# A change to a kernel

A Trainium2 kernel in raw Bass. Each change is traced through the code before it is run; then its result is given, and at the end why.

## The inputs

From the reference program:

~~~python
kernel_name = 'mk_decoder_postln_d1_seqx_r4_9a6dfa'
~~~

The reference program's inputs, by name, type and shape:

~~~text
x: float32 [16, 256, 512]
ctx_2048: float32 [16, 256, 512]
L0_attn_Wq: float32 [512, 512]
L0_attn_bq: float32 [512]
L0_attn_Bq: float32 [16, 512]
L0_attn_Aq: float32 [512, 16]
L0_attn_Wk: float32 [512, 512]
L0_attn_bk: float32 [512]
L0_attn_Bk: float32 [16, 512]
L0_attn_Ak: float32 [512, 16]
L0_attn_Wv: float32 [512, 512]
L0_attn_bv: float32 [512]
L0_attn_Bv: float32 [16, 512]
L0_attn_Av: float32 [512, 16]
L0_attn_Wo: float32 [512, 512]
L0_attn_bo: float32 [512]
L0_attn_Bo: float32 [16, 512]
L0_attn_Ao: float32 [512, 16]
L0_xattn_decay: float32 [1, 16, 1]
L0_ffn_w1: float32 [2048, 512]
L0_ffn_b1: float32 [2048]
L0_ffn_ln_g: float32 [2048]
L0_ffn_ln_b: float32 [2048]
L0_ffn_w2: float32 [512, 2048]
L0_ffn_b2: float32 [512]
~~~

## The kernel

This version passes the check below. Parts that the changes do not touch are left out, as marked.

~~~python
from contextlib import ExitStack
import numpy as np
import concourse.bass as bass
from concourse import mybir
F32 = mybir.dt.float32
F32R = mybir.dt.float32r
BF16 = mybir.dt.bfloat16
I16 = mybir.dt.int16
FP8 = mybir.dt.float8e4
ACT = mybir.ActivationFunctionType
ALU = mybir.AluOpType
AX_X = mybir.AxisListType.X
P = 128
NB = 16
T = 256
NT = T // P
D = 512
KC = D // P
HEADS = 16
HD = D // HEADS
GH = P // HD
NG = HEADS // GH
RANK = 16
LORA_SCALE = 8.0 / RANK
SM_SCALE = float(HD) ** -0.5
INNER = 2048
FC = INNER // P
FW = 512
NF = INNER // FW
EPS = 1e-5
QMAX = 127.0
SCAN_SCALE = 2.0 ** -48
SCAN_EPS = EPS * SCAN_SCALE * SCAN_SCALE
STATE_MAX = 1e16
VAR_LIMIT = float(np.finfo(np.float32).max) / D * SCAN_SCALE * SCAN_SCALE
ROUND = 12582912.0
INT_BIAS = 16384.0
NPART = 3
NROW = NPART * NPART
NROWS = 3
LAST_LAG = 3
def decoder_kernel(nc, x, xT, ctxT, W, Bm, At, bq, bk, bv, bo, decay, w1T, b1, ln_g, ln_b, w2T, b2, out):
    b1_scratch = nc.dram_tensor("b1_scratch", (NPART, INNER), BF16, kind="Internal").ap()
    with ExitStack() as ctx:
        def sb(name, shape, dt):
            return ctx.enter_context(nc.sbuf_tensor(name, shape, dt))
        w_hi = {n: sb(f"w{n}_hi", [P, KC, D], F32R) for n in "qkvo"}
        w_lo = {n: sb(f"w{n}_lo", [P, KC, D], F32R) for n in "qkvo"}
        w1 = sb("w1", [P, KC, INNER], FP8)
        w2 = sb("w2", [P, FC, D], FP8)
        g_tile = sb("g_tile", [P, INNER], F32)
        b_tile = sb("b_tile", [P, INNER], F32)
        b1_rows = sb("b1_rows", [NROW, INNER], BF16)
        bo_tile = sb("bo_tile", [P, D], F32)
        b2_tile = sb("b2_tile", [P, D], F32)
# ... lines 56 to 59 left out
        decay_col = sb("decay_col", [P, KC], F32)
# ... lines 61 to 83 left out
        rows = [sb(f"rows{i}", [P, NT, D], F32) for i in range(NROWS)]
        ctx_sb = sb("ctx_sb", [P, KC, T], F32)
# ... lines 86 to 91 left out
        b1_parts = sb("b1_parts", [P, NPART, FC], BF16)
# ... lines 93 to 100 left out
        wave = ctx.enter_context(nc.psum_tensor("wave", [P, GH, FW], F32))
        bank = [wave[:, i, :] for i in range(GH)]
        bank += [ctx.enter_context(nc.psum_tensor(f"bank{i}", [P, FW], F32))[:, :] for i in range(GH, 8)]
        sems = {}
        def sem(name):
            sems[name] = ctx.enter_context(nc.semaphore(name))
            return sems[name]
        u_const = sem("u_const")
        u_gain = sem("u_gain")
        u_w = {n: sem(f"u_w{n}") for n in "qkvo"}
        u_lora = sem("u_lora")
        u_pool = sem("u_pool")
        u_merge = sem("u_merge")
        u_merged = sem("u_merged")
        u_hi = sem("u_hi")
        u_lo = sem("u_lo")
        u_fold = sem("u_fold")
        u_bo = sem("u_bo")
        u_b1 = sem("u_b1")
        u_b1_out = sem("u_b1_out")
        u_b1_in = sem("u_b1_in")
        u_ffw = [sem(f"u_ffw{i}") for i in range(2 * NT)]
        u_abs = sem("u_abs")
        u_tot = sem("u_tot")
        u_scale = sem("u_scale")
        u_mul = sem("u_mul")
        u_tern = sem("u_tern")
        PE, AC, DV, PO, SP = "pe", "act", "dve", "pool", "sp"
# ... lines 129 to 148 left out
        S = {n: sem(n) for _, n, _ in table}
        def wait(eng, name, b, k):
            if b * per[name] + k > 0:
                eng.wait_ge(S[name], b * per[name] + k)
        def alive(j, lag):
            return 0 <= j - lag < NB
        def batches(body):
            for j in range(NB + LAST_LAG):
                body(j)
        def h_of(b, q):
            return h[NT * (b % 2) + q]
        def rows_of(b):
            return rows[b % NROWS]
# ... lines 162 to 166 left out
        users += [("f", u, 1, "silu_done", u + 1) for u in range(8)]
        bank_no = {u[:2]: 6 + i % 2 for i, u in enumerate(users)}
        def bank_of(name, index):
            return bank[bank_no[name, index]]
        X_MAX, X_AX, X_INV, X_SC, X_MUL, X_DEQ, X_IDEQ, X_R1, X_R2, X_VR, X_MS, X_RMS = range(12)
        R_VE, R_STD, R_USED, R_NB = range(4)
        Z_MAX, Z_AX, Z_INV, Z_SC, Z_MUL, Z_DEQ, Z_RMS = range(7)
        H_SUM, H_NMEAN, H_VS, H_VE, H_RSTD, H_NB, H_ZSS, H_ZMS = range(8)
        def lora(m):
            t = (*rows, ctx_sb)[m][0:RANK, :, :].rearrange("p a b -> p (a b)")
            return t[:, 0:D], t[:, D:2 * D]
        staged = {n: h[i][:, :] for i, n in enumerate("qkvo")}
        def flat(t):
            return t.rearrange("p a b -> p (a b)")
        def merge_bank(m, kc):
            return bank[(4 if m == 1 else 0) + kc]
        block = ctx.enter_context(nc.Block())
        @block.sync
        def _(sp):
            for n in "qkvo":
                sp.dma_start(staged[n], flat(W[n])).then_inc(u_w[n], 16)
            sp.dma_start(bias_qk[:, 0, :], bq).then_inc(u_const, 16)
            sp.dma_start(bias_qk[:, 1, :], bk).then_inc(u_const, 16)
            sp.dma_start(bv_col[:, :], bv).then_inc(u_const, 16)
            for r in range(GH):
                sp.dma_start(decay_col[r * HD:(r + 1) * HD, :],
                             decay[r:r + 1, :].to_broadcast([HD, KC])).then_inc(u_const, 16)
            sp.dma_start(bo_tile[:, :], bo.to_broadcast([P, D])).then_inc(u_const, 16)
            sp.dma_start(b2_tile[:, :], b2.to_broadcast([P, D])).then_inc(u_const, 16)
            sp.dma_start(b1_cols[:, 0, :], b1).then_inc(u_const, 16)
            sp.dma_start(g_tile[:, :], ln_g.to_broadcast([P, INNER])).then_inc(u_gain, 16)
            sp.dma_start(b_tile[:, :], ln_b.to_broadcast([P, INNER])).then_inc(u_gain, 16)
            sp.wait_ge(u_b1, 5)
            for k in range(NPART):
                sp.dma_start(b1_scratch[k].rearrange("(p f) -> p f", p=P),
                             b1_parts[:, k, :]).then_inc(u_b1_out, 16)
            sp.wait_ge(u_b1_out, 16 * NPART)
            for k in range(NPART):
                sp.dma_start(b1_rows[k * NPART:(k + 1) * NPART, :], b1_scratch).then_inc(u_b1_in, 16)
            def ffn_chunk(n):
                src = w1T[:, n, :] if n < 4 else flat(w2T[:, 4 * (n - 4):4 * (n - 3), :])
                if n < 3:
                    sp.wait_ge(u_lo, n + 1)
                elif n == 3:
                    sp.wait_ge(u_lo, 4)
                    sp.wait_ge(u_bo, 1)
                else:
                    sp.wait_ge(u_tern, n - 3)
                sp.dma_start(h[n % 4][:, :], src).then_inc(u_ffw[n % 4], 16)
            for n in range(4):
                ffn_chunk(n)
            def load_xT(b):
                wait(sp, "x_lo", b - 1, 1)
                sp.dma_start(xT_in[:, :, :], xT[b]).then_inc(S["xT_loaded"], 16)
            def load_ctx(b):
                wait(sp, "rT_ready", b - 1, 2)
                if b == 0:
                    sp.wait_ge(u_merge, 4)
                sp.dma_start(ctx_sb[:, :, :], ctxT[b]).then_inc(S["ctx_loaded"], 16)
            def load_rows(b):
                wait(sp, "out_stored", b - NROWS, 32)
                sp.dma_start(rows_of(b)[:, :, :],
                             x[b].rearrange("(q p) d -> p q d", p=P)).then_inc(S["x_loaded"], 16)
            def store_out(b, q):
                wait(sp, "norm3", b, q + 1)
                sp.dma_start(out[b, q * P:(q + 1) * P, :], rows_of(b)[:, q, :]).then_inc(S["out_stored"], 16)
            def body(j):
                if alive(j, -1):
                    load_xT(j + 1)
                if alive(j, 3):
                    store_out(j - 3, 0)
                if j == 0:
                    load_ctx(0)
                    load_rows(0)
                    for n in range(4, 8):
                        ffn_chunk(n)
                else:
                    if alive(j, 0):
                        load_ctx(j)
                    if alive(j, 3):
                        store_out(j - 3, 1)
                    if alive(j, 0):
                        load_rows(j)
            batches(body)
            wait(sp, "out_stored", NB - 1, 32)
        @block.gpsimd
        def _(po):
            po.memset(ident[:, :], 0.0).then_inc(u_pool, 1)
            po.memset(ones[:, :], 1.0).then_inc(u_pool, 1)
            po.memset(neg_half[:, :], -0.5).then_inc(u_pool, 1)
            po.memset(neg_round[:, :], -ROUND).then_inc(u_pool, 1)
            po.wait_ge(u_pool, 1)
            po.affine_select(out=ident[:, :], in_=ident[:, :], compare_op=ALU.not_equal, fill=1.0, base=0,
                             pattern=[[-1, P]], channel_multiplier=1).then_inc(u_pool, 1)
            po.wait_ge(u_pool, 5)
            po.tensor_copy(ident_bf[:, :], ident[:, :]).then_inc(u_pool, 1)
            po.memset(ones_wide[:, :], 1.0).then_inc(u_pool, 1)
            po.memset(shift[:, :, :, :].rearrange("p t j r -> p (t j r)"), 0.0).then_inc(u_pool, 1)
            po.memset(neg_int[:, :], -INT_BIAS).then_inc(u_pool, 1)
            def x_lo(b):
                wait(po, "x_hi", b, 1)
                wait(po, "qk_ready", b - 1, 4)
                wait(po, "v_ready", b - 1, 2)
                po.tensor_tensor(flat(xT_lo[:, :, :]), flat(xT_in[:, :, :]), flat(xT_hi[:, :, :].bitcast(F32)),
                                 ALU.subtract).then_inc(S["x_lo"], 1)
            def attn_split(b, c):
                wait(po, "attn_done", b, c + 1)
                if c == 0:
                    wait(po, "o_ready", b - 1, 2)
                po.tensor_scalar(attn_hi[:, c, :], attn[:, :], 1.0, 0.0, ALU.mult,
                                 ALU.add).then_inc(S["attn_split"], 1)
                wait(po, "attn_split", b, 2 * c + 1)
                po.tensor_tensor(attn_lo[:, c, :], attn[:, :], attn_hi[:, c, :].bitcast(F32),
                                 ALU.subtract).then_inc(S["attn_split"], 1)
            def inverse_std1(b):
                r = rstd[:, 0, :, :]
                wait(po, "ln1", b, 6)
                po.tensor_scalar(r[:, R_VE, :], mean_var[:, 0, :, 1], 1.0, EPS, ALU.mult,
                                 ALU.add).then_inc(S["rstd1"], 1)
                wait(po, "rstd1", b, 1)
                po.tensor_tensor(r[:, R_USED, :], r[:, R_VE, :], neg_half[:, :], ALU.pow).then_inc(S["rstd1"], 1)
                wait(po, "rstd1", b, 2)
                for q in range(NT):
                    last = po.tensor_scalar(r[:, R_NB, q:q + 1], mean_var[:, 0, q, 0:1], r[:, R_USED, q:q + 1],
                                            -1.0, ALU.mult, ALU.mult)
                last.then_inc(S["rstd1"], 1)
            def inverse_std2(b):
                r = rstd[:, 1, :, :]
                var = mean_var[:, 1, :, 1]
                wait(po, "ln2", b, 6)
                po.tensor_scalar(r[:, R_VE, :], var, 1.0, SCAN_EPS, ALU.mult, ALU.add).then_inc(S["rstd2"], 1)
                wait(po, "rstd2", b, 1)
                po.tensor_tensor(r[:, R_STD, :], r[:, R_VE, :], neg_half[:, :], ALU.pow).then_inc(S["rstd2"], 1)
                wait(po, "rstd2", b, 2)
                for q in range(NT):
                    last = po.tensor_scalar(r[:, R_USED, q:q + 1], var[:, q:q + 1], VAR_LIMIT,
                                            r[:, R_STD, q:q + 1], ALU.is_le, ALU.mult)
                last.then_inc(S["rstd2"], 1)
                wait(po, "rstd2", b, 3)
                for q in range(NT):
                    last = po.tensor_scalar(r[:, R_NB, q:q + 1], mean_var[:, 1, q, 0:1], r[:, R_USED, q:q + 1],
                                            -1.0, ALU.mult, ALU.mult)
                last.then_inc(S["rstd2"], 1)
            def inverse_std3(b, q):
                r = rstd[:, 2, :, q:q + 1]
                wait(po, "ln3", b, 3 * (q + 1))
                po.tensor_scalar(r[:, R_VE, :], mean_var[:, 2, q, 1:2], 1.0, EPS, ALU.mult,
                                 ALU.add).then_inc(S["rstd3"], 1)
                wait(po, "rstd3", b, 3 * q + 1)
                po.tensor_tensor(r[:, R_USED, :], r[:, R_VE, :], neg_half[:, 0:1], ALU.pow).then_inc(S["rstd3"], 1)
# ... lines 317 to 319 left out
            def res1(b):
                wait(po, "x_loaded", b, 16)
                for q in range(NT):
                    po.tensor_tensor(rows_of(b)[:, q, :], rows_of(b)[:, q, :], bo_tile[:, :],
                                     ALU.add).then_inc(S["res1"], 1)
            def res2(b):
                for q in range(NT):
                    wait(po, "x_quant", b, 6 + q)
                    po.tensor_tensor(rows_of(b)[:, q, :], rows_of(b)[:, q, :], b2_tile[:, :],
                                     ALU.add).then_inc(S["res2"], 1)
            def x_rms(b):
                r = rstd[:, 1, R_USED, :]
# ... lines 332 to 337 left out
                po.tensor_scalar(qx[:, X_VR, :], qx[:, X_MS, :], 1.0, EPS, ALU.mult,
                                 ALU.add).then_inc(S["x_rms"], 1)
                wait(po, "x_rms", b, 3)
                po.tensor_tensor(qx[:, X_RMS, :], qx[:, X_VR, :], neg_half[:, :], ALU.pow).then_inc(S["x_rms"], 1)
            def neg_mean(b, q):
                wait(po, "gelu_done", b, q + 1)
                po.tensor_scalar(fs[:, q, H_NMEAN:H_NMEAN + 1], fs[:, q, H_SUM:H_SUM + 1], -1.0 / INNER, 0.0,
                                 ALU.mult, ALU.add).then_inc(S["h_stat"], 1)
            def h_rstd(b, q):
                f = fs[:, q, :]
                wait(po, "h_var", b, q + 1)
                po.tensor_scalar(f[:, H_VE:H_VE + 1], f[:, H_VS:H_VS + 1], 1.0 / INNER, EPS, ALU.mult,
                                 ALU.add).then_inc(S["h_stat"], 1)
                wait(po, "h_stat", b, 3 + 3 * q)
                po.tensor_tensor(f[:, H_RSTD:H_RSTD + 1], f[:, H_VE:H_VE + 1], neg_half[:, 0:1],
# ... lines 353 to 356 left out
            def g_mul(b, q):
                wait(po, "h_normed", b, q + 1)
                po.tensor_tensor(h_of(b, q)[:, :], h_of(b, q)[:, :], g_tile[:, :], ALU.mult).then_inc(S["g_mul"], 1)
            def z_rms(b, q):
                f = fs[:, q, :]
                wait(po, "z_squared", b, q + 1)
                wait(po, "z_quant", b - 1, 6 * q + 4)
                po.tensor_scalar(f[:, H_ZMS:H_ZMS + 1], f[:, H_ZSS:H_ZSS + 1], 1.0 / INNER, EPS, ALU.mult,
                                 ALU.add).then_inc(S["z_rms"], 1)
                wait(po, "z_rms", b, 2 * q + 1)
                po.tensor_tensor(fz[:, q, Z_RMS:Z_RMS + 1], f[:, H_ZMS:H_ZMS + 1], neg_half[:, 0:1],
                                 ALU.pow).then_inc(S["z_rms"], 1)
            po.wait_ge(u_pool, 9)
            x_lo(0)
            po.wait_ge(u_bo, 1)
            po.wait_ge(u_const, 16 * 10)
            po.wait_ge(u_gain, 16 * 2)
            def body(j):
                if alive(j, 1):
                    res1(j - 1)
                if alive(j, 2):
                    neg_mean(j - 2, 0)
                    neg_mean(j - 2, 1)
                if alive(j, 3):
                    inverse_std3(j - 3, 0)
                if alive(j, 2):
                    h_rstd(j - 2, 0)
                    g_mul(j - 2, 0)
                if alive(j, 0):
                    attn_split(j, 0)
                if alive(j, 2):
                    h_rstd(j - 2, 1)
                if alive(j, 1):
                    inverse_std1(j - 1)
                if alive(j, -1):
                    x_lo(j + 1)
                if alive(j, 0):
                    attn_split(j, 1)
                if alive(j, 2):
                    g_mul(j - 2, 1)
                if alive(j, 3):
                    inverse_std3(j - 3, 1)
                if alive(j, 1):
                    inverse_std2(j - 1)
                    x_rms(j - 1)
                if alive(j, 2):
                    z_rms(j - 2, 0)
                if alive(j, 0):
                    attn_split(j, 2)
                if alive(j, 1):
                    res2(j - 1)
                if alive(j, 2):
                    z_rms(j - 2, 1)
                if alive(j, 0):
                    attn_split(j, 3)
            batches(body)
        @block.scalar
        def _(ac):
            def weight_hi(m, n):
                ac.wait_ge(u_merged, KC * (m + 1))
                ac.activation(flat(w_hi[n][:, :, :]), staged[n], ACT.Identity).then_inc(u_hi, 1)
            def probs_of(b, c):
                wait(ac, "shifted_ready", b, c + 1)
                wait(ac, "pv_ready", b, c)
                for kt in range(NT):
                    ac.activation(probs[:, kt, :, :], wave[:, :, kt * T:(kt + 1) * T], ACT.Exp,
                                  scale=SM_SCALE).then_inc(S["probs_ready"], 1)
            def x_hi(b):
                wait(ac, "xT_loaded", b, 16)
                wait(ac, "qk_ready", b - 1, 4)
                wait(ac, "v_ready", b - 1, 2)
                ac.activation(flat(xT_hi[:, :, :]), flat(xT_in[:, :, :]), ACT.Identity).then_inc(S["x_hi"], 1)
            def qk_hi(b, c):
                wait(ac, "qk_ready", b, c + 1)
                wait(ac, "shifted_ready", b, c - 1)
                for i in range(2):
                    ac.activation(qk_parts[c % 2][:, 1 + i, :], bank[5][:, i * T:(i + 1) * T], ACT.Identity,
                                  bias=bias_qk[:, i, c:c + 1]).then_inc(S["qk_hi"], 1)
            def shiftT(b, c):
                wait(ac, "shiftT_ready", b, c + 1)
                wait(ac, "shifted_ready", b, c)
                ac.activation(shift_rows[:, :], bank[0][:, 0:T], ACT.Identity).then_inc(S["shiftT_stored"], 1)
            def v_store(b, q):
                wait(ac, "pv_ready", b - 2, 4)
                wait(ac, "v_ready", b, q + 1)
                ac.activation(v_sb[b % 2][:, q, :], bank_of("v", q), ACT.Identity).then_inc(S["v_stored"], 1)
            def ctx_square(b):
                wait(ac, "ctx_loaded", b, 16)
                ac.activation(flat(ctx_sb[:, :, :]), flat(ctx_sb[:, :, :]), ACT.Square,
                              scale=SCAN_SCALE ** 0.5).then_inc(S["ctx_squared"], 1)
            def normalise(ln, b, q):
                r = rstd[:, ln - 1, :, q:q + 1]
                wait(ac, f"rstd{ln}", b, 3 * (q + 1) if ln == 3 else per[f"rstd{ln}"])
                ac.activation(rows_of(b)[:, q, :], rows_of(b)[:, q, :], ACT.Identity, scale=r[:, R_USED, :],
                              bias=r[:, R_NB, :]).then_inc(S[f"norm{ln}"], 1)
# ... lines 452 to 466 left out
            def gelu(b, q):
                wait(ac, "silu_done", b, NF * (q + 1))
                wait(ac, "h_stat", b - 1, 2 + 3 * (q + 1))
                ac.activation(h_of(b, q)[:, :], h_of(b, q)[:, :], ACT.Gelu,
                              accum_out=fs[:, q, H_SUM:H_SUM + 1]).then_inc(S["gelu_done"], 1)
            def h_var(b, q):
                wait(ac, "h_stat", b, q + 1)
                if q == 0:
                    wait(ac, "z_squared", b - 1, 2)
                else:
                    wait(ac, "h_var", b, 1)
                ac.activation(junk[:, :], h_of(b, q)[:, :], ACT.Square, bias=fs[:, q, H_NMEAN:H_NMEAN + 1],
                              accum_out=fs[:, q, H_VS:H_VS + 1]).then_inc(S["h_var"], 1)
            def h_norm(b, q):
                wait(ac, "h_stat", b, 5 + 3 * q)
                ac.activation(h_of(b, q)[:, :], h_of(b, q)[:, :], ACT.Identity, scale=fs[:, q, H_RSTD:H_RSTD + 1],
                              bias=fs[:, q, H_NB:H_NB + 1]).then_inc(S["h_normed"], 1)
# ... lines 484 to 498 left out
            def ternary_store(n):
                dst = w1[:, n, :] if n < 4 else flat(w2[:, 4 * (n - 4):4 * (n - 3), :])
                ac.wait_ge(u_mul, 2 * n + 2)
                ac.activation(dst, h[n % 4][:, :], ACT.Identity, bias=neg_round[:, :],
                              saturate=False).then_inc(u_tern, 1)
            def weight_sums(n):
                ac.wait_ge(u_ffw[n % 4], 16 * (n // 4 + 1))
                if n:
                    ac.wait_ge(u_abs, n)
                ac.activation(junk[:, :], h[n % 4][:, :], ACT.Abs, accum_out=w_abs[:, n:n + 1]).then_inc(u_abs, 1)
            for r in range(4):
                lora_B, lora_A = lora(r)
                ac.dma_start(lora_B, Bm["qkvo"[r]]).then_inc(u_lora, 16)
                ac.dma_start(lora_A, At["qkvo"[r]]).then_inc(u_lora, 16)
            ac.dma_start(xT_in[:, :, :], xT[0]).then_inc(S["xT_loaded"], 16)
            x_hi(0)
            for m, n in enumerate("qkv"):
                weight_hi(m, n)
            ac.wait_ge(u_const, 16 * 10)
            qk_hi(0, 0)
            qk_hi(0, 1)
            weight_hi(3, "o")
            v_store(0, 0)
            v_store(0, 1)
            shiftT(0, 0)
            def body(j):
                if alive(j, 0):
                    probs_of(j, 0)
                if alive(j, 2):
                    h_var(j - 2, 0)
                if alive(j, 0):
                    qk_hi(j, 2)
                if alive(j, 2):
                    h_norm(j - 2, 0)
                    h_var(j - 2, 1)
                if j < 2:
                    weight_sums(4 * j + 0)
                    weight_sums(4 * j + 1)
# ... lines 537 to 604 left out
        def _(dv):
            def merge(m, n):
                dv.wait_ge(u_w[n], 16)
                dv.wait_ge(u_merge, m + 1)
                for kc in range(KC):
                    w = staged[n][:, kc * D:(kc + 1) * D]
                    dv.scalar_tensor_tensor(w, merge_bank(m, kc)[:, :], LORA_SCALE, w, ALU.mult,
                                            ALU.add).then_inc(u_merged, 1)
            def weight_lo(m, n):
                dv.wait_ge(u_hi, m + 1)
                dv.tensor_tensor(flat(w_lo[n][:, :, :]), staged[n], flat(w_hi[n][:, :, :].bitcast(F32)),
                                 ALU.subtract).then_inc(u_lo, 1)
            def maxima(b, c):
                wait(dv, "scores_ready", b, c + 1)
                wait(dv, "shiftT_ready", b, c)
                dv.tensor_reduce(shift[:, :, :, 0].rearrange("p t j -> p j t"),
                                 wave[:, :, :].rearrange("p j (t k) -> p j t k", t=NT), axis=AX_X,
                                 op=ALU.max, negate=True).then_inc(S["max_done"], 1)
            def qk_lo(b, c):
                wait(dv, "qk_hi", b, 2 * (c + 1))
                for i in range(2):
                    parts = qk_parts[c % 2]
                    dv.scalar_tensor_tensor(parts[:, 3 * i, :], bank[5][:, i * T:(i + 1) * T],
                                            bias_qk[:, i, c:c + 1], parts[:, 1 + i, :].bitcast(F32), ALU.add,
                                            ALU.subtract).then_inc(S["qk_lo"], 1)
# ... lines 630 to 667 left out
            def quantise_x(b):
                def f(k):
                    return qx[:, k, :]
                step = [0]
                def done(ins):
                    step[0] += 1
                    ins.then_inc(S["x_quant"], 1)
                    wait(dv, "x_quant", b, step[0])
# ... lines 676 to 685 left out
                for q in range(NT):
                    step[0] += 1
                    dv.tensor_scalar(x_round[:, q, :], rows_of(b)[:, q, :], qx[:, X_MUL, q:q + 1], ROUND + INT_BIAS,
                                     ALU.mult, ALU.add).then_inc(S["x_quant"], 1)
                done(dv.tensor_scalar(f(X_DEQ), f(X_INV), w_mean[:, 0:1], None, ALU.mult))
                done(dv.reciprocal(f(X_IDEQ), f(X_DEQ)))
# ... lines 692 to 699 left out
            def z_add(b, q):
                wait(dv, "g_mul", b, q + 1)
                dv.tensor_tensor(h_of(b, q)[:, :], h_of(b, q)[:, :], b_tile[:, :], ALU.add).then_inc(S["z_added"], 1)
            def z_max(b, q):
                wait(dv, "z_added", b, 2 * q + 1)
                dv.tensor_reduce(fz[:, q, Z_MAX:Z_MAX + 1], h_of(b, q)[:, :], axis=AX_X, op=ALU.max,
                                 apply_absolute_value=True).then_inc(S["z_added"], 1)
            def quantise_z(b, q):
                def f(k):
                    return fz[:, q, k:k + 1]
                step = [6 * q]
                def done(ins):
                    step[0] += 1
                    ins.then_inc(S["z_quant"], 1)
                    wait(dv, "z_quant", b, step[0])
# ... lines 715 to 723 left out
                dv.tensor_scalar(h_of(b, q)[:, :], h_of(b, q)[:, :], f(Z_MUL), ROUND + INT_BIAS, ALU.mult,
                                 ALU.add).then_inc(S["z_quant"], 1)
            def hqT_move(b):
                wait(dv, "y_ready", b - 1, 2)
                wait(dv, "hT_ready", b, 2)
                dv.tensor_scalar(hqT[:, 8:16, :].rearrange("p a b -> p (a b)"), bank_of("h", 1).bitcast(I16),
                                 -INT_BIAS, None, ALU.add).then_inc(S["hqT_moved"], 1)
            def layernorm3_sum(b, q):
                wait(dv, "y_ready", b, q + 1)
                wait(dv, "res2", b, q + 1)
                dv.scalar_tensor_tensor(rows_of(b)[:, q, :], bank_of("y", q), fz[:, q, Z_DEQ:Z_DEQ + 1],
                                        rows_of(b)[:, q, :], ALU.mult, ALU.add).then_inc(S["ln3"], 1)
                statistics(3, b, q, 3 * q + 1, rows_of(b)[:, q, :])
            def ternary(n):
                w = h[n % 4][:, :]
                g = n // 4
                dv.tensor_scalar(w, w, w_scale[:, g:g + 1], ROUND, ALU.mult, ALU.add).then_inc(u_mul, 1)
                dv.wait_ge(u_mul, 2 * n + 1)
                dv.tensor_scalar(w, w, ROUND + 1.0, ROUND - 1.0, ALU.min, ALU.max).then_inc(u_mul, 1)
            def weight_scale(g):
                dv.wait_ge(u_gain, 16 * 2)
                dv.wait_ge(u_abs, 4 * (g + 1))
                dv.tensor_reduce(w_sum[:, g:g + 1], w_abs[:, 4 * g:4 * g + 4], axis=AX_X,
                                 op=ALU.add).then_inc(u_scale, 1)
                dv.wait_ge(u_tot, g + 1)
                dv.tensor_scalar(w_mean[:, g:g + 1], bank[7][:, 0:1], 1.0 / (D * INNER), 1e-5, ALU.mult,
                                 ALU.max).then_inc(u_scale, 1)
                dv.wait_ge(u_scale, 3 * g + 2)
                dv.reciprocal(w_scale[:, g:g + 1], w_mean[:, g:g + 1]).then_inc(u_scale, 1)
                dv.wait_ge(u_scale, 3 * (g + 1))
            dv.wait_ge(u_const, 16 * 10)
            b1_col, b1_r1, b1_r2 = (b1_cols[:, k, :] for k in range(3))
            b1_p = [b1_parts[:, k, :] for k in range(3)]
            dv.tensor_copy(b1_p[0], b1_col).then_inc(u_b1, 1)
            dv.wait_ge(u_b1, 1)
            dv.tensor_tensor(b1_r1, b1_col, b1_p[0], ALU.subtract).then_inc(u_b1, 1)
            dv.wait_ge(u_b1, 2)
            dv.tensor_copy(b1_p[1], b1_r1).then_inc(u_b1, 1)
            dv.wait_ge(u_b1, 3)
            dv.tensor_tensor(b1_r2, b1_r1, b1_p[1], ALU.subtract).then_inc(u_b1, 1)
            dv.wait_ge(u_b1, 4)
            dv.tensor_copy(b1_p[2], b1_r2).then_inc(u_b1, 1)
            merge(0, "q")
            merge(1, "k")
            weight_lo(0, "q")
            weight_lo(1, "k")
            merge(2, "v")
            qk_lo(0, 0)
            weight_lo(2, "v")
            merge(3, "o")
            qk_lo(0, 1)
            weight_lo(3, "o")
            dv.wait_ge(u_fold, 1)
            dv.tensor_tensor(bo_tile[:, :], bank[4][:, :], bo_tile[:, :], ALU.add).then_inc(u_bo, 1)
            dv.wait_ge(u_pool, 9)
            maxima(0, 0)
            def body(j):
                if alive(j, 3):
                    layernorm3_sum(j - 3, 0)
                if alive(j, 1):
                    layernorm1_sum(j - 1, 0)
                if alive(j, 0):
                    maxima(j, 1)
                    attn_norm(j, 0)
                    qk_lo(j, 2)
                if alive(j, 1):
                    layernorm1_sum(j - 1, 1)
                if alive(j, 2):
                    z_add(j - 2, 0)
                if alive(j, 0):
                    maxima(j, 2)
                    attn_norm(j, 1)
                if j < 2:
                    weight_scale(j)
                if alive(j, 0):
                    qk_lo(j, 3)
                if alive(j, 2):
                    z_max(j - 2, 0)
                if alive(j, 3):
                    layernorm3_sum(j - 3, 1)
                if alive(j, 1):
                    layernorm2_sum(j - 1, 0)
                    layernorm2_sum(j - 1, 1)
                if alive(j, 2):
                    z_add(j - 2, 1)
                if j < 2:
                    ternary(4 * j)
                    ternary(4 * j + 1)
                if alive(j, 0):
                    maxima(j, 3)
                    attn_norm(j, 2)
                if alive(j, -1):
                    qk_lo(j + 1, 0)
                if alive(j, 1):
                    quantise_x(j - 1)
                if alive(j, 2):
                    quantise_z(j - 2, 0)
                if j < 2:
                    ternary(4 * j + 2)
                    ternary(4 * j + 3)
                if alive(j, -1):
                    maxima(j + 1, 0)
                if alive(j, 2):
                    hqT_move(j - 2)
                if alive(j, 0):
                    attn_norm(j, 3)
                if alive(j, -1):
                    qk_lo(j + 1, 1)
                if alive(j, 2):
                    z_max(j - 2, 1)
                    quantise_z(j - 2, 1)
                if alive(j, 0):
                    scan(j)
            batches(body)
        @block.tensor
        def _(pe):
            pe.wait_ge(u_lora, 16 * 8)
            def lora_product(m):
                lora_B, lora_A = lora(m)
                if m >= 2:
                    pe.wait_ge(u_merged, KC * m if m == 3 else KC)
                for kc in range(KC):
                    last = pe.matmul(merge_bank(m, kc)[:, :], lora_B[:, kc * P:(kc + 1) * P], lora_A,
                                     start=True, stop=True)
                last.then_inc(u_merge, 1)
            for m in range(3):
                lora_product(m)
            def split_product(psum, terms):
                pairs = [p for lh, ll, rh, rl in terms for p in ((lh, rh), (lh, rl), (ll, rh))]
                for i, (lhsT, rhs) in enumerate(pairs):
                    last = pe.matmul(psum, lhsT, rhs, start=(i == 0), stop=(i == len(pairs) - 1))
                return last
            def qk(b, c):
                wait(pe, "x_lo", b, 1)
                wait(pe, "qk_lo", b, 2 * c)
                for i, n in enumerate("qk"):
                    last = split_product(
                        bank[5][:, i * T:(i + 1) * T],
                        [(w_hi[n][:, kc, c * P:(c + 1) * P], w_lo[n][:, kc, c * P:(c + 1) * P],
                          xT_hi[:, kc, :], xT_lo[:, kc, :]) for kc in range(KC)])
                last.then_inc(S["qk_ready"], 1)
            def scores(b, c):
                wait(pe, "qk_lo", b, 2 * (c + 1))
                wait(pe, "probs_ready", b, 2 * c)
                parts = qk_parts[c % 2]
                for qt in range(NT):
                    for i, (qp, kp) in enumerate(((0, 2), (1, 2), (1, 3))):
                        for head in range(GH):
                            at = slice(head * HD, (head + 1) * HD)
                            last = pe.matmul(bank[head][:, qt * T:(qt + 1) * T],
                                             parts[at, qp, qt * P:(qt + 1) * P], parts[at, kp, :],
                                             start=(i == 0), stop=(i == 2))
                last.then_inc(S["scores_ready"], 1)
            def shiftT(b, c):
                wait(pe, "max_done", b, c + 1)
                for qt in range(NT):
                    last = pe.transpose(bank[0][:, qt * P:(qt + 1) * P],
                                        shift[:, qt, :, :].rearrange("p j r -> p (j r)"), ident[:, :])
                last.then_inc(S["shiftT_ready"], 1)
            def shifted(b, c):
                wait(pe, "shiftT_stored", b, c + 1)
                parts = qk_parts[c % 2]
                for kt in range(NT):
                    ks = slice(kt * P, (kt + 1) * P)
                    for i, (qp, kp) in enumerate(((0, 2), (1, 2), (1, 3), (None, None))):
                        for head in range(GH):
                            at = slice(head * HD, (head + 1) * HD)
                            keys = ones_wide[at, :] if kp is None else parts[at, kp, ks]
                            queries = shift_rows[at, :] if qp is None else parts[at, qp, :]
                            last = pe.matmul(bank[head][:, kt * T:(kt + 1) * T], keys, queries,
                                             start=(i == 0), stop=(i == 3))
                last.then_inc(S["shifted_ready"], 1)
            def weighted(b, c):
                wait(pe, "attn_done", b, c)
# ... lines 898 to 904 left out
                for kt in range(NT):
                    for i in range(GH):
                        last = pe.matmul(bank[4][i * HD:(i + 1) * HD, T:2 * T], ones[:, :], probs[:, kt, i, :],
                                         start=(kt == 0), stop=(kt == NT - 1))
                last.then_inc(S["pv_ready"], 1)
            def take(j, name, index, needs, b, k):
                at = [u[:2] for u in users].index((name, index))
# ... lines 912 to 921 left out
            def v(j, q):
                p = take(j, "v", q, "x_lo", j + 1, 1)
                split_product(p[:, :], [(xT_hi[:, kc, q * P:(q + 1) * P], xT_lo[:, kc, q * P:(q + 1) * P],
                                         w_hi["v"][:, kc, :], w_lo["v"][:, kc, :])
                                        for kc in range(KC)]).then_inc(S["v_ready"], 1)
            def o(j, q):
                p = take(j, "o", q, "attn_split", j - 1, 8)
                split_product(p[:, :], [(attn_hi[:, kc, q * P:(q + 1) * P], attn_lo[:, kc, q * P:(q + 1) * P],
                                         w_hi["o"][:, kc, :], w_lo["o"][:, kc, :])
                                        for kc in range(KC)]).then_inc(S["o_ready"], 1)
            def r(j, q):
                p = take(j, "r", q, "scan_done", j - 1, 5)
                for kc in range(KC):
                    last = pe.transpose(p[:, kc * P:(kc + 1) * P], ctx_sb[:, kc, q * P:(q + 1) * P], ident[:, :])
                last.then_inc(S["rT_ready"], 1)
            def xq(j, q):
                p = take(j, "x", q, "x_quant", j - 1, 14)[:, :].bitcast(BF16)
# ... lines 939 to 942 left out
            def f(j, u):
# ... lines 944 to 947 left out
                pe.matmul(p[:, :], invT[:, q, :], b1_rows[:, n * FW:(n + 1) * FW], start=False,
                          stop=True).then_inc(S["f_ready"], 1)
            def hT(j, n):
                q = n // 2
                p = take(j, "h", n, "z_quant", j - 2 - q, 6 * (q + 1))[:, :].bitcast(BF16)
                low = h_of(j - 2 - q, q)[:, :].bitcast(BF16)
                for i in range(8):
                    k = 8 * (n % 2) + i
                    last = pe.transpose(p[:, i * P:(i + 1) * P], low[:, 2 * k * P:2 * (k + 1) * P:2], ident_bf[:, :])
                last.then_inc(S["hT_ready"], 1)
            def y(j, q):
                p = take(j, "y", q, "hqT_stored", j - 3, 1 + 2 * q)
                wait(pe, "hqT_moved", j - 3, 1)
                for k in range(FC):
                    last = pe.matmul(p[:, :], hqT[:, k, :], w2[:, k, :], start=(k == 0), stop=(k == FC - 1))
                last.then_inc(S["y_ready"], 1)
            def weight_total(g):
                pe.wait_ge(u_scale, 3 * g + 1)
                if g == 0:
                    wait(pe, "v_stored", 0, 2)
                else:
                    wait(pe, "ln1", 0, 1)
                pe.matmul(bank[7][:, 0:1], ones[:, 0:1].to_broadcast([P, P]), w_sum[:, g:g + 1], start=True,
                          stop=True).then_inc(u_tot, 1)
                pe.wait_ge(u_scale, 3 * g + 2)
            pe.wait_ge(u_lo, 2)
            qk(0, 0)
            qk(0, 1)
            lora_product(3)
            pe.wait_ge(u_const, 16 * 10)
            pe.wait_ge(u_merged, KC * 4)
            for kc in range(KC):
                last = pe.matmul(bank[4][:, :], bv_col[:, kc:kc + 1].to_broadcast([P, P]),
                                 staged["o"][:, kc * D:(kc + 1) * D], start=(kc == 0), stop=(kc == KC - 1))
            last.then_inc(u_fold, 1)
            pe.wait_ge(u_pool, 9)
            scores(0, 0)
            v(-1, 0)
            v(-1, 1)
            shiftT(0, 0)
            pe.wait_ge(u_bo, 1)
            pe.wait_ge(u_lo, 4)
            shifted(0, 0)
            def body(j):
                if alive(j, 3):
                    y(j, 0)
                if alive(j, 1):
                    o(j, 0)
                if alive(j, 0):
                    qk(j, 2)
                    scores(j, 1)
                    weighted(j, 0)
                if alive(j, 1):
                    o(j, 1)
                if alive(j, 0):
                    shiftT(j, 1)
# ... lines 1004 to 1046 left out
                if j == 1:
                    pe.wait_ge(u_tern, 8)
                    pe.wait_ge(u_b1_in, 16 * NPART)
                if alive(j, 1):
                    for u in range(NF):
# ... lines 1052 to 1060 left out
def kernel(**inputs):
# ... lines 1062 to 1064 left out
    arrays = {}
    def put(name, value):
        arrays[name] = np.ascontiguousarray(value)
    def channels_first(v):
        return v.reshape(NB, T, KC, P).transpose(0, 3, 2, 1)
    put("x", a["x"])
    put("xT", channels_first(a["x"]))
    put("ctxT", channels_first(a["ctx_2048"]))
    for n in "qkvo":
        put(f"W{n}", a[f"L0_attn_W{n}"].T.reshape(KC, P, D).transpose(1, 0, 2))
        put(f"B{n}", a[f"L0_attn_B{n}"])
        put(f"A{n}", a[f"L0_attn_A{n}"].T)
    for n in "qkv":
        put(f"b{n}", a[f"L0_attn_b{n}"].reshape(KC, P).T)
    put("bo", a["L0_attn_bo"].reshape(1, D))
    put("decay", a["L0_xattn_decay"].reshape(NG, GH).T)
    put("w1T", a["L0_ffn_w1"].T.reshape(KC, P, INNER).transpose(1, 0, 2))
    put("w2T", a["L0_ffn_w2"].T.reshape(FC, P, D).transpose(1, 0, 2))
    put("b1", a["L0_ffn_b1"].reshape(P, FC))
    put("ln_g", a["L0_ffn_ln_g"].reshape(1, INNER))
    put("ln_b", a["L0_ffn_ln_b"].reshape(1, INNER))
    put("b2", a["L0_ffn_b2"].reshape(1, D))
    nc = bacc.Bacc("TRN2", target_bir_lowering=False, num_devices=1, dynamic_dma_scratch_size=1024)
    ap = {n: nc.dram_tensor(n, v.shape, mybir.dt.from_np(v.dtype), kind="ExternalInput").ap()
          for n, v in arrays.items()}
    out = nc.dram_tensor("out", (NB, T, D), F32, kind="ExternalOutput").ap()
    decoder_kernel(nc, ap["x"], ap["xT"], ap["ctxT"], {n: ap[f"W{n}"] for n in "qkvo"},
                   {n: ap[f"B{n}"] for n in "qkvo"}, {n: ap[f"A{n}"] for n in "qkvo"},
                   ap["bq"], ap["bk"], ap["bv"], ap["bo"], ap["decay"], ap["w1T"], ap["b1"],
                   ap["ln_g"], ap["ln_b"], ap["w2T"], ap["b2"], out)
    res = run_bass_kernel_spmd(nc, [arrays], core_ids=[0])
    return res.results[0]["out"]
~~~

## The check

Each version is built for the chip and then run in the instruction-level simulator with its race detector on. The run must end, and the outputs must be finite and agree with the reference within bounds. A version can fail by a data race, a semaphore race, a deadlock, NaN or inf, wrong values, a read of memory that it has not written, or a refusal by the build. The simulator fills memory that was never written with NaN and refuses most reads of bytes that still belong to an earlier tile.

## Change 1, to the kernel above

~~~diff
--- before.py
+++ after.py
@@ -39,7 +39,7 @@
 NROW = NPART * NPART
 NROWS = 3
 LAST_LAG = 3
-def decoder_kernel(nc, x, xT, ctxT, W, Bm, At, bq, bk, bv, bo, decay, w1T, b1, ln_g, ln_b, w2T, b2, out):
+def decoder_kernel(nc, x, xT, ctxT, W, L, bq, bk, bv, bo, decay, w1T, b1, ln_g, ln_b, w2T, b2, out):
     b1_scratch = nc.dram_tensor("b1_scratch", (NPART, INNER), BF16, kind="Internal").ap()
     with ExitStack() as ctx:
         def sb(name, shape, dt):
@@ -108,12 +108,14 @@
         u_const = sem("u_const")
         u_gain = sem("u_gain")
         u_w = {n: sem(f"u_w{n}") for n in "qkvo"}
-        u_lora = sem("u_lora")
+        u_lora = {n: sem(f"u_lora{n}") for n in "qkvo"}
         u_pool = sem("u_pool")
         u_merge = sem("u_merge")
         u_merged = sem("u_merged")
         u_hi = sem("u_hi")
         u_lo = sem("u_lo")
+        u_lo_late = sem("u_lo_late")
+        u_rows = sem("u_rows")
         u_fold = sem("u_fold")
         u_bo = sem("u_bo")
         u_b1 = sem("u_b1")
@@ -173,8 +175,7 @@
         Z_MAX, Z_AX, Z_INV, Z_SC, Z_MUL, Z_DEQ, Z_RMS = range(7)
         H_SUM, H_NMEAN, H_VS, H_VE, H_RSTD, H_NB, H_ZSS, H_ZMS = range(8)
         def lora(m):
-            t = (*rows, ctx_sb)[m][0:RANK, :, :].rearrange("p a b -> p (a b)")
-            return t[:, 0:D], t[:, D:2 * D]
+            return (*rows, ctx_sb)[m][:, :, :].rearrange("p a b -> p (a b)")[:, 0:P + D]
         staged = {n: h[i][:, :] for i, n in enumerate("qkvo")}
         def flat(t):
             return t.rearrange("p a b -> p (a b)")
@@ -183,38 +184,39 @@
         block = ctx.enter_context(nc.Block())
         @block.sync
         def _(sp):
-            for n in "qkvo":
+            def load_weight(n):
                 sp.dma_start(staged[n], flat(W[n])).then_inc(u_w[n], 16)
+            load_weight("q")
             sp.dma_start(bias_qk[:, 0, :], bq).then_inc(u_const, 16)
             sp.dma_start(bias_qk[:, 1, :], bk).then_inc(u_const, 16)
+            load_weight("k")
+            load_weight("v")
+            load_weight("o")
             sp.dma_start(bv_col[:, :], bv).then_inc(u_const, 16)
-            for r in range(GH):
-                sp.dma_start(decay_col[r * HD:(r + 1) * HD, :],
-                             decay[r:r + 1, :].to_broadcast([HD, KC])).then_inc(u_const, 16)
-            sp.dma_start(bo_tile[:, :], bo.to_broadcast([P, D])).then_inc(u_const, 16)
-            sp.dma_start(b2_tile[:, :], b2.to_broadcast([P, D])).then_inc(u_const, 16)
             sp.dma_start(b1_cols[:, 0, :], b1).then_inc(u_const, 16)
-            sp.dma_start(g_tile[:, :], ln_g.to_broadcast([P, INNER])).then_inc(u_gain, 16)
-            sp.dma_start(b_tile[:, :], ln_b.to_broadcast([P, INNER])).then_inc(u_gain, 16)
-            sp.wait_ge(u_b1, 5)
-            for k in range(NPART):
-                sp.dma_start(b1_scratch[k].rearrange("(p f) -> p f", p=P),
-                             b1_parts[:, k, :]).then_inc(u_b1_out, 16)
-            sp.wait_ge(u_b1_out, 16 * NPART)
-            for k in range(NPART):
-                sp.dma_start(b1_rows[k * NPART:(k + 1) * NPART, :], b1_scratch).then_inc(u_b1_in, 16)
+            sp.dma_start(bo_tile[:, :], bo.to_broadcast([P, D])).then_inc(u_rows, 16)
+            sp.dma_start(b2_tile[:, :], b2.to_broadcast([P, D])).then_inc(u_rows, 16)
             def ffn_chunk(n):
                 src = w1T[:, n, :] if n < 4 else flat(w2T[:, 4 * (n - 4):4 * (n - 3), :])
-                if n < 3:
+                if n < 2:
                     sp.wait_ge(u_lo, n + 1)
+                elif n == 2:
+                    sp.wait_ge(u_lo_late, 1)
                 elif n == 3:
-                    sp.wait_ge(u_lo, 4)
+                    sp.wait_ge(u_lo_late, 2)
                     sp.wait_ge(u_bo, 1)
                 else:
                     sp.wait_ge(u_tern, n - 3)
                 sp.dma_start(h[n % 4][:, :], src).then_inc(u_ffw[n % 4], 16)
-            for n in range(4):
-                ffn_chunk(n)
+            ffn_chunk(0)
+            ffn_chunk(1)
+            ffn_chunk(2)
+            ffn_chunk(3)
+            sp.dma_start(g_tile[:, :], ln_g.to_broadcast([P, INNER])).then_inc(u_gain, 16)
+            sp.dma_start(b_tile[:, :], ln_b.to_broadcast([P, INNER])).then_inc(u_gain, 16)
+            for r in range(GH):
+                sp.dma_start(decay_col[r * HD:(r + 1) * HD, :],
+                             decay[r:r + 1, :].to_broadcast([HD, KC])).then_inc(u_gain, 16)
             def load_xT(b):
                 wait(sp, "x_lo", b - 1, 1)
                 sp.dma_start(xT_in[:, :, :], xT[b]).then_inc(S["xT_loaded"], 16)
@@ -238,6 +240,13 @@
                 if j == 0:
                     load_ctx(0)
                     load_rows(0)
+                    sp.wait_ge(u_b1, 5)
+                    for k in range(NPART):
+                        sp.dma_start(b1_scratch[k].rearrange("(p f) -> p f", p=P),
+                                     b1_parts[:, k, :]).then_inc(u_b1_out, 16)
+                    sp.wait_ge(u_b1_out, 16 * NPART)
+                    for k in range(NPART):
+                        sp.dma_start(b1_rows[k * NPART:(k + 1) * NPART, :], b1_scratch).then_inc(u_b1_in, 16)
                     for n in range(4, 8):
                         ffn_chunk(n)
                 else:
@@ -368,9 +377,13 @@
                                  ALU.pow).then_inc(S["z_rms"], 1)
             po.wait_ge(u_pool, 9)
             x_lo(0)
+            for m, n in ((2, "v"), (3, "o")):
+                po.wait_ge(u_hi, m + 1)
+                po.tensor_tensor(flat(w_lo[n][:, :, :]), staged[n], flat(w_hi[n][:, :, :].bitcast(F32)),
+                                 ALU.subtract).then_inc(u_lo_late, 1)
             po.wait_ge(u_bo, 1)
-            po.wait_ge(u_const, 16 * 10)
-            po.wait_ge(u_gain, 16 * 2)
+            po.wait_ge(u_rows, 16 * 2)
+            po.wait_ge(u_gain, 16 * 6)
             def body(j):
                 if alive(j, 1):
                     res1(j - 1)
@@ -506,18 +519,18 @@
                 if n:
                     ac.wait_ge(u_abs, n)
                 ac.activation(junk[:, :], h[n % 4][:, :], ACT.Abs, accum_out=w_abs[:, n:n + 1]).then_inc(u_abs, 1)
-            for r in range(4):
-                lora_B, lora_A = lora(r)
-                ac.dma_start(lora_B, Bm["qkvo"[r]]).then_inc(u_lora, 16)
-                ac.dma_start(lora_A, At["qkvo"[r]]).then_inc(u_lora, 16)
+            ac.dma_start(lora(0), L["q"]).then_inc(u_lora["q"], 16)
+            ac.dma_start(lora(1), L["k"]).then_inc(u_lora["k"], 16)
             ac.dma_start(xT_in[:, :, :], xT[0]).then_inc(S["xT_loaded"], 16)
+            ac.dma_start(lora(2), L["v"]).then_inc(u_lora["v"], 16)
+            ac.dma_start(lora(3), L["o"]).then_inc(u_lora["o"], 16)
             x_hi(0)
             for m, n in enumerate("qkv"):
                 weight_hi(m, n)
-            ac.wait_ge(u_const, 16 * 10)
+            ac.wait_ge(u_const, 16 * 4)
             qk_hi(0, 0)
+            weight_hi(3, "o")
             qk_hi(0, 1)
-            weight_hi(3, "o")
             v_store(0, 0)
             v_store(0, 1)
             shiftT(0, 0)
@@ -741,7 +754,7 @@
                 dv.wait_ge(u_mul, 2 * n + 1)
                 dv.tensor_scalar(w, w, ROUND + 1.0, ROUND - 1.0, ALU.min, ALU.max).then_inc(u_mul, 1)
             def weight_scale(g):
-                dv.wait_ge(u_gain, 16 * 2)
+                dv.wait_ge(u_gain, 16 * 6)
                 dv.wait_ge(u_abs, 4 * (g + 1))
                 dv.tensor_reduce(w_sum[:, g:g + 1], w_abs[:, 4 * g:4 * g + 4], axis=AX_X,
                                  op=ALU.add).then_inc(u_scale, 1)
@@ -751,7 +764,21 @@
                 dv.wait_ge(u_scale, 3 * g + 2)
                 dv.reciprocal(w_scale[:, g:g + 1], w_mean[:, g:g + 1]).then_inc(u_scale, 1)
                 dv.wait_ge(u_scale, 3 * (g + 1))
-            dv.wait_ge(u_const, 16 * 10)
+            merge(0, "q")
+            merge(1, "k")
+            weight_lo(0, "q")
+            weight_lo(1, "k")
+            merge(2, "v")
+            dv.wait_ge(u_const, 16 * 4)
+            qk_lo(0, 0)
+            merge(3, "o")
+            qk_lo(0, 1)
+            dv.wait_ge(u_pool, 9)
+            maxima(0, 0)
+            dv.wait_ge(u_fold, 1)
+            dv.wait_ge(u_rows, 16 * 2)
+            dv.tensor_tensor(bo_tile[:, :], bank[4][:, :], bo_tile[:, :], ALU.add).then_inc(u_bo, 1)
+            dv.wait_ge(u_const, 16 * 4)
             b1_col, b1_r1, b1_r2 = (b1_cols[:, k, :] for k in range(3))
             b1_p = [b1_parts[:, k, :] for k in range(3)]
             dv.tensor_copy(b1_p[0], b1_col).then_inc(u_b1, 1)
@@ -763,20 +790,6 @@
             dv.tensor_tensor(b1_r2, b1_r1, b1_p[1], ALU.subtract).then_inc(u_b1, 1)
             dv.wait_ge(u_b1, 4)
             dv.tensor_copy(b1_p[2], b1_r2).then_inc(u_b1, 1)
-            merge(0, "q")
-            merge(1, "k")
-            weight_lo(0, "q")
-            weight_lo(1, "k")
-            merge(2, "v")
-            qk_lo(0, 0)
-            weight_lo(2, "v")
-            merge(3, "o")
-            qk_lo(0, 1)
-            weight_lo(3, "o")
-            dv.wait_ge(u_fold, 1)
-            dv.tensor_tensor(bo_tile[:, :], bank[4][:, :], bo_tile[:, :], ALU.add).then_inc(u_bo, 1)
-            dv.wait_ge(u_pool, 9)
-            maxima(0, 0)
             def body(j):
                 if alive(j, 3):
                     layernorm3_sum(j - 3, 0)
@@ -837,14 +850,14 @@
             batches(body)
         @block.tensor
         def _(pe):
-            pe.wait_ge(u_lora, 16 * 8)
             def lora_product(m):
-                lora_B, lora_A = lora(m)
+                t = lora(m)
+                pe.wait_ge(u_lora["qkvo"[m]], 16)
                 if m >= 2:
                     pe.wait_ge(u_merged, KC * m if m == 3 else KC)
                 for kc in range(KC):
-                    last = pe.matmul(merge_bank(m, kc)[:, :], lora_B[:, kc * P:(kc + 1) * P], lora_A,
-                                     start=True, stop=True)
+                    at = slice(kc * HD, (kc + 1) * HD)
+                    last = pe.matmul(merge_bank(m, kc)[:, :], t[at, 0:P], t[at, P:P + D], start=True, stop=True)
                 last.then_inc(u_merge, 1)
             for m in range(3):
                 lora_product(m)
@@ -972,25 +985,27 @@
                 pe.wait_ge(u_scale, 3 * g + 2)
             pe.wait_ge(u_lo, 2)
             qk(0, 0)
+            lora_product(3)
             qk(0, 1)
-            lora_product(3)
-            pe.wait_ge(u_const, 16 * 10)
             pe.wait_ge(u_merged, KC * 4)
+            scores(0, 0)
+            pe.wait_ge(u_const, 16 * 4)
             for kc in range(KC):
                 last = pe.matmul(bank[4][:, :], bv_col[:, kc:kc + 1].to_broadcast([P, P]),
                                  staged["o"][:, kc * D:(kc + 1) * D], start=(kc == 0), stop=(kc == KC - 1))
             last.then_inc(u_fold, 1)
             pe.wait_ge(u_pool, 9)
-            scores(0, 0)
+            shiftT(0, 0)
+            pe.wait_ge(u_lo_late, 1)
             v(-1, 0)
+            shifted(0, 0)
             v(-1, 1)
-            shiftT(0, 0)
             pe.wait_ge(u_bo, 1)
-            pe.wait_ge(u_lo, 4)
-            shifted(0, 0)
             def body(j):
                 if alive(j, 3):
                     y(j, 0)
+                if j == 1:
+                    pe.wait_ge(u_lo_late, 2)
                 if alive(j, 1):
                     o(j, 0)
                 if alive(j, 0):
@@ -1072,8 +1087,10 @@
     put("ctxT", channels_first(a["ctx_2048"]))
     for n in "qkvo":
         put(f"W{n}", a[f"L0_attn_W{n}"].T.reshape(KC, P, D).transpose(1, 0, 2))
-        put(f"B{n}", a[f"L0_attn_B{n}"])
-        put(f"A{n}", a[f"L0_attn_A{n}"].T)
+        low_rank = np.zeros((KC, HD, P + D), np.float32)
+        low_rank[:, :RANK, :P] = a[f"L0_attn_B{n}"].reshape(RANK, KC, P).transpose(1, 0, 2)
+        low_rank[:, :RANK, P:] = a[f"L0_attn_A{n}"].T
+        put(f"L{n}", low_rank.reshape(P, P + D))
     for n in "qkv":
         put(f"b{n}", a[f"L0_attn_b{n}"].reshape(KC, P).T)
     put("bo", a["L0_attn_bo"].reshape(1, D))
@@ -1089,7 +1106,7 @@
           for n, v in arrays.items()}
     out = nc.dram_tensor("out", (NB, T, D), F32, kind="ExternalOutput").ap()
     decoder_kernel(nc, ap["x"], ap["xT"], ap["ctxT"], {n: ap[f"W{n}"] for n in "qkvo"},
-                   {n: ap[f"B{n}"] for n in "qkvo"}, {n: ap[f"A{n}"] for n in "qkvo"},
+                   {n: ap[f"L{n}"] for n in "qkvo"},
                    ap["bq"], ap["bk"], ap["bv"], ap["bo"], ap["decay"], ap["w1T"], ap["b1"],
                    ap["ln_g"], ap["ln_b"], ap["w2T"], ap["b2"], out)
     res = run_bass_kernel_spmd(nc, [arrays], core_ids=[0])
~~~

### Trace

1. Hunks in order.
- Signature: `Bm, At` become `L`.
- Semaphores: `u_lora` becomes one per weight; `u_lo_late` and `u_rows` are new.
- `lora(m)`: now a [128, 640] view of `rows[0..2]` or `ctx_sb`.
- SP: loads reordered. `u_const` gets 4 increments of 16, `u_rows` 2, `u_gain` 6. Chunks 2 and 3 wait on `u_lo_late`. The b1 round trip moves into body j = 0.
- Pool: takes over `w_lo["v"]` and `w_lo["o"]`; waits become `u_rows` 32 and `u_gain` 96.
- ACT: four lora DMAs, `u_const` 64, `weight_hi(3, "o")` before `qk_hi(0, 1)`.
- DVE: `weight_scale` waits `u_gain` 96; merges come before the b1 split; `maxima(0, 0)` comes before the bo addition.
- PE: lora matmuls on 32-row slices; prologue reordered (banks 0 to 7); `u_lo_late` waits.
- Host: packed `L{n}` arrays of [128, 640].

2. Lora packing. The view is 1024 floats wide per partition, and 0:640 fits. The host fills rows kc*32 to kc*32+15 with B chunk kc and with A, and zeros in the other 16 rows. `t[at, 0:P]` and `t[at, P:P + D]` share start partition 0, 32, 64 or 96, so each product is B-chunk transposed times A with K = 32. Each goes to its own bank, and the Trainium skill's rule that row tiles must not share a bank at once is met. `pe.wait_ge(u_lora["qkvo"[m]], 16)` covers the single DMA on each semaphore.

3. Are the lora bytes overwritten early? `load_ctx(0)` waits `sp.wait_ge(u_merge, 4)`, and `load_rows` follows it on SP. All four products have completed by then, which closes it.

4. Does each constant have its wait? `u_const` reaches 64 from bq, bk, bv and b1; ACT waits 64 before `qk_hi(0, 0)`, DVE before `qk_lo(0, 0)` and before the b1 split, PE before reading `bv_col`. `bo_tile` is covered by `u_rows` 32 on DVE, and Pool waits both `u_bo` and `u_rows`. `decay_col` counts in `u_gain`; DVE waits 96 in `weight_scale(0)`, ahead of `scan(0)` in body 0. The body of `scan` is left out. All these waits use the full total of their semaphore, so increments of several DMAs cannot be mistaken for one another.

5. Staged weights. `h[2]` is read by ACT (`u_hi` 3) and by Pool, which waits `u_hi` 3 and then increments `u_lo_late` to 1. Chunk 2 waits for that. `h[3]` is read by `weight_hi(3)`, by Pool (`u_lo_late` 2) and by the fold on PE; chunk 3 waits `u_lo_late` 2 and `u_bo` 1, and the bo addition waits `u_fold`. Ordered. Pool touches SBUF only in the new subtraction, so none of its operands there is in PSUM, which Pool cannot access.

6. PE prologue, first half. `qk(0, 0)` waits `u_lo` 2 and `x_lo` 1. `lora_product(3)` waits `u_merged` 12; DVE reaches that with `merge(2, "v")` before `qk_lo(0, 0)`. `qk(0, 1)` waits `qk_lo` 2; DVE needs `qk_hi` 2 from ACT, which needs `qk_ready` 1. Then ACT `weight_hi(3, "o")` waits `u_merged` 16; DVE's `merge(3, "o")` needs `u_merge` 4, already issued on PE. No cycle there.

7. Banks. `scores(0, 0)` writes banks 0 to 3 after `pe.wait_ge(u_merged, KC * 4)`, so `merge(3)` has finished reading them. The fold writes bank 4, last read by `merge(1)` and covered by `u_merged`. `maxima(0, 0)` reads banks 0 to 3 while the fold writes bank 4, a different bank. `shiftT(0, 0)` on PE waits `max_done` 1. DVE reaches `maxima(0, 0)` after `qk_lo(0, 1)` and `u_pool` 9; it does not wait for `u_fold` first. No block here either.

8. PE prologue, second half, in its new order: `shiftT(0, 0)`, `pe.wait_ge(u_lo_late, 1)`, `v(-1, 0)`, `shifted(0, 0)`, `v(-1, 1)`, `pe.wait_ge(u_bo, 1)`. Does `shifted(0, 0)` depend on something behind `v(-1, 1)`? It begins `wait(pe, "shiftT_stored", b, c + 1)`. With b = 0, c = 0 the value is 0 * per + 1 = 1, so it is a real wait.

9. Who raises `shiftT_stored`? ACT's `shiftT`, through `.then_inc(S["shiftT_stored"], 1)`. From `qk_hi(0, 0)` on, the ACT prologue after the change is: `qk_hi(0, 0)`, `weight_hi(3, "o")`, `qk_hi(0, 1)`, `v_store(0, 0)`, `v_store(0, 1)`, `shiftT(0, 0)`. The last three are unchanged context lines.

10. What do the two stores wait for? `wait(ac, "v_ready", b, q + 1)`: for q = 0 the value is 1, for q = 1 it is 2. `v_ready` rises by one per `v` call, in `.then_inc(S["v_ready"], 1)`. After `v(-1, 0)` it stands at 1, so `v_store(0, 0)` runs. `v_store(0, 1)` needs 2.

11. The second increment comes only from `v(-1, 1)`, which sits behind `shifted(0, 0)` in PE's stream. The loop's `v` calls come later still. The Trainium skill states that TensorE's matmuls start and complete in program order and that ScalarE's queue is strict FIFO, so neither engine passes its wait. PE waits for `shiftT_stored` = 1, which is behind ACT's `v_store(0, 1)`; ACT waits for `v_ready` = 2, which is behind PE's `shifted(0, 0)`. That is a closed cycle, met on every schedule.

12. Could the left-out `take` break it? It is called inside `v` and returns a bank; it cannot bring `v(-1, 1)` ahead of `shifted(0, 0)` in the printed stream. In the earlier order both `v` calls came before `shiftT(0, 0)` and `shifted(0, 0)`, so `v_ready` reached 2 without ACT's shift store.

13. Remaining places. Body waits `u_lo_late` 2 at j = 1 before `o(1, 0)`, the first reader of `w_lo["o"]`. The b1 round trip waits `u_b1` 5 and then `u_b1_out` 48, and PE waits `u_b1_in` 48 at j == 1. These are sound as printed but lie past the stall.

14. Weighing: no race, unwritten read or illegal operand was found before the prologue's cycle. The PE and ACT cycle in steps 8 to 11 is certain and met first. The forecast is a deadlock in the prologue.

Verdict before the run: it deadlocks (chance of passing: 2 in 100).

### Result

The version deadlocked.

~~~text
DeadlockException: Deadlock detected!
simulate(): machine quiescent with 46 timeline(s) still parked — deadlock:
  core 0 I-1829: parked on SemWait { wait: SyncWait { sync_type: semaphore, id: 134, ant_name: Some("v_ready"), wait_mode: sem_ge_imm, wait_value: Some(2), wait_reg: None }, receive_overhead_ns: 8 }
  core 0 I-275: parked on SemWait { wait: SyncWait { sync_type: semaphore, id: 162, ant_name: Some("attn_done"), wait_mode: sem_ge_imm, wait_value: Some(1), wait_reg: None }, receive_overhead_ns: 35 }
  core 0 I-3892: parked on SemWait { wait: SyncWait { sync_type: semaphore, id: 132, ant_name: Some("scores_ready"), wait_mode: sem_ge_imm, wait_value: Some(2), wait_reg: None }, receive_overhead_ns: 11 }
  core 0 I-6922: parked on SemWait { wait: SyncWait { sync_type: semaphore, id: 147, ant_name: Some("shiftT_stored"), wait_mode: sem_ge_imm, wait_value: Some(1), wait_reg: None }, receive_overhead_ns: 29 }
[cut]
~~~

## Trying a fix

Steps 8 to 11 found this. I-1829 is `v_store(0, 1)` parked on `v_ready` 2; I-6922 is `shifted(0, 0)` parked on `shiftT_stored` 1. ACT's shift store must precede its second v store. The message is cut.

~~~diff
--- before.py
+++ after.py
@@ -533,6 +533,6 @@
             qk_hi(0, 1)
             v_store(0, 0)
+            shiftT(0, 0)
             v_store(0, 1)
-            shiftT(0, 0)
             def body(j):
                 if alive(j, 0):
~~~

ACT now needs only `v_ready` 1 and `shiftT_ready` 1 before it raises `shiftT_stored`; both come from PE calls ahead of `shifted(0, 0)`. PE then reaches `v(-1, 1)`, which feeds the second store. PE keeps its new order, and every count is unchanged. `weight_total(0)` still waits for both stores. The left risk is a fault past the stall, such as a left-out reader of a constant moved to `u_gain` or `u_rows`; the printed waits look complete. Chance of passing: 88 in 100.

The patched version passed the check.

The run confirms that ACT's swap clears the stall and that no later fault reaches the check; the patched version was not run on a chip. It cures the cycle and keeps PE's new order. As before the patch, `probs_of(0, 0)` stands behind `v_store(0, 1)`, hence behind `v(-1, 1)`. "Must precede" is too strong: PE's `v(-1, 1)` before `shifted(0, 0)` would also break this cycle (not run).

## Why change 1 failed

The rule comes from the code's waits and from the Trainium skill's pages on PSUM and TensorE: ScalarE's queue is strict FIFO and matmuls keep program order, so two engines whose waits each need an increment behind the other's cannot proceed. Before the change, both `v` calls preceded PE's `shifted(0, 0)`, and this protected ACT's order of stores. A chip would hang likewise (not run).

The trace in hindsight. The forecast of a deadlock was right, and steps 8 to 11 decided it. One clause of step 13 is false: the b1 round trip does not lie past the stall. SP is not in the cycle, and DVE, parked at `scores_ready` 2 in its body, has already issued the b1 split that raises `u_b1` to 5; of the waits in that sentence, only PE's at j == 1 lies past the stall. Recounted: `u_const` 4 × 16 = 64, `u_gain` 6 × 16 = 96, `u_merged` 12 then 16, lora view 640 of 1024 floats. Step 12 met the left-out `take` and rested on the printed call order, not on its body; step 4 said that `scan` is left out. The failing run settles the cycle alone. The patched version keeps the changes examined in steps 2 to 7 and 13, and the check raised nothing against them, though no run tested one of them alone. No second fault showed.

To carry over. When one engine's prologue calls are reordered, replay the partner engine's order beside it: for each wait, find the call that raises the needed count and the waits that stand ahead of that call on its own engine. If following them, through one engine or several, leads back to the first wait, the kernel deadlocks.
